# A change to a kernel

A Trainium2 kernel in raw Bass. Each change is traced through the code before it is run; then its result is given, and at the end why.

## The inputs

From the reference program:

~~~python
kernel_name = 'mk_metaformer_d1_conv_nchw2048_r4_ada68d'
_drawn_inputs = setup_inputs
def setup_inputs(seed: int=0):
    np.random.seed(seed)
    _w = jnp.asarray
    def _rec_inputs():
        import jax
        import jax.numpy as jnp
        _gk = jax.random.key(seed)
        x = -7.109e-05 + 0.9999 * jax.random.normal(jax.random.fold_in(_gk, 1), (8, 512, 16, 16), jnp.float32)
        return x
    x = _rec_inputs()
    def _L0_conv_setup():
        import jax, jax.numpy as jnp
        import numpy as np
        BN_EPS = 1e-05
        key = jax.random.key(seed)
        k1, k2 = jax.random.split(key)
        B, C, H, W = (8, 512, 16, 16)
        x = jax.random.normal(k1, (B, C, H, W), dtype=jnp.float32)
        cfc_w = jax.random.normal(k2, (C, 3), dtype=jnp.float32) * 0.1
        bn_w = jnp.ones((C,), dtype=jnp.float32)
        bn_b = jnp.zeros((C,), dtype=jnp.float32)
        return {'x': x, 'cfc_w': cfc_w, 'bn_w': bn_w, 'bn_b': bn_b}
    _L0_conv_all = _L0_conv_setup()
    _L0_conv_in = {k: v for k, v in _L0_conv_all.items() if k in ('cfc_w', 'bn_w', 'bn_b')}
    del _L0_conv_all
    def _L0_ffn_setup():
        import jax, jax.numpy as jnp
        import numpy as np
        def _glu(x, wg, wu, wd):
            return jax.nn.silu(x @ wg) * (x @ wu) @ wd
        key = jax.random.key(seed)
        ks = jax.random.split(key, 8)
        B, S, H, I, E = (4, 512, 512, 512, 8)
        s = 0.02
        return {'hidden_states': jax.random.normal(ks[0], (B, S, H), jnp.float32), 'router_w': jax.random.normal(ks[1], (E, H), jnp.float32) * s, 'w1': jax.random.normal(ks[2], (E, H, I), jnp.float32) * s, 'v1': jax.random.normal(ks[3], (E, H, I), jnp.float32) * s, 'w2': jax.random.normal(ks[4], (E, I, H), jnp.float32) * s, 'shared_gate': jax.random.normal(ks[5], (I, H), jnp.float32) * s, 'shared_up': jax.random.normal(ks[6], (I, H), jnp.float32) * s, 'shared_down': jax.random.normal(ks[7], (H, I), jnp.float32) * s}
    _L0_ffn_all = _L0_ffn_setup()
    _L0_ffn_in = {k: v for k, v in _L0_ffn_all.items() if k in ('router_w', 'w1', 'v1', 'w2', 'shared_gate', 'shared_up', 'shared_down')}
    del _L0_ffn_all
    return {'x': x, 'L0_conv_cfc_w': _L0_conv_in['cfc_w'], 'L0_conv_bn_w': _L0_conv_in['bn_w'], 'L0_conv_bn_b': _L0_conv_in['bn_b'], 'L0_ffn_router_w': _L0_ffn_in['router_w'], 'L0_ffn_w1': _L0_ffn_in['w1'], 'L0_ffn_v1': _L0_ffn_in['v1'], 'L0_ffn_w2': _L0_ffn_in['w2'], 'L0_ffn_shared_gate': _L0_ffn_in['shared_gate'], 'L0_ffn_shared_up': _L0_ffn_in['shared_up'], 'L0_ffn_shared_down': _L0_ffn_in['shared_down']}
def setup_inputs(seed=0):
    import zlib
    import numpy as np
    out = dict(_drawn_inputs(seed))
    spreads = {'L0_conv_bn_w': (1.0, 0.6), 'L0_conv_bn_b': (0.0, 0.522)}
    factors = {'L0_ffn_router_w': 2.829, 'L0_ffn_w1': 2.685}
    for name, (base, spread) in spreads.items():
        noise = np.random.default_rng([zlib.crc32(name.encode()), seed]).standard_normal(out[name].shape)
        drawn = base * np.exp(spread * noise) if base else spread * noise
        out[name] = jnp.asarray(drawn.astype(out[name].dtype))
    for name, factor in factors.items():
        out[name] = (out[name] * factor).astype(out[name].dtype)
    return out
~~~

## The kernel

This version passes the check below. Parts that the changes do not touch are left out, as marked.

~~~python
from contextlib import ExitStack
import concourse.bass as bass
from concourse import mybir
F32 = mybir.dt.float32
F32R = mybir.dt.float32r
BF16 = mybir.dt.bfloat16
I32 = mybir.dt.int32
U32 = mybir.dt.uint32
ALU = mybir.AluOpType
ACT = mybir.ActivationFunctionType
AX_X = mybir.AxisListType.X
ds = bass.ds
P = 128
# ... lines 14 to 16 left out
BIG = 2.0 ** 100
MEAN, STD, MAX = range(3)
GATE, UP, DOWN = range(3)
HI, LO = range(2)
RING = 4
SEARCH_FROM, SEARCH_TO = -24.0, 24.0
# ... lines 23 to 28 stand in the diff
FLAG_COL, COLS = 12, 16
def program(nc, B, x_tok, conv_par, router, weights, xn_d, z_d, out):
    T, C = x_tok.shape
    TPB = T // B
    NT = T // P
    KC = C // P
    E = router.shape[1] // KC
# ... lines 36 to 44 stand in the diff
        def ps(name, shape, dt=F32):
            return ctx.enter_context(nc.psum_tensor(name, shape, dt))
        def sem(name):
            return ctx.enter_context(nc.semaphore(name))
        x_sb = sb("x_sb", [P, NT, C])
        w_parts = sb("w_parts", [P, 2, 3, 2, KC, C], F32R)
        w_raw = sb("w_raw", [P, 3, KC, C])
        xT = sb("xT", [P, RING, 2, KC, P], F32R)
        tiles = sb("tiles", [P, RING, C])
        hidden = sb("hidden", [P, 2, C])
        hT = sb("hT", [P, 2, 2, KC, P], F32R)
        diag = sb("diag", [P, 2, C], F32R)
        scratch = sb("scratch", [P, 2176])
        xg = tiles
        zg = x_sb[:, 0:RING, :]
        ident = sb("ident", [P, P])
        ones = sb("ones", [P, P])
# ... lines 62 to 69 stand in the diff
        pidx = sb("pidx", [P, 2])
        tile_start = sb("tile_start", [P, NT])
# ... lines 72 to 79 stand in the diff
        bn_parts = sb("bn_parts", [P, 4, 6])
        tok_mv = sb("tok_mv", [P, NT, 2])
        tok_rstd = sb("tok_rstd", [P, NT])
        tok_shift = sb("tok_shift", [P, NT])
# ... lines 84 to 98 stand in the diff
        slotinfo = sb("slotinfo", [P, 3, NB])
        tokidx = sb("tokidx", [P, NB], U32)
        scatidx = sb("scatidx", [P, NB], U32)
        rtmp = tiles[:, :, :].rearrange("p a c -> p (a c)")
        tab = scratch[0:1, 1024:1024 + (NB + 1) * COLS].bitcast(I32).rearrange("p (b c) -> p b c", c=COLS)
        GU = ps("GU", [P, 4, C])
        th = ps("th", [P, C])
        tx = ps("tx", [P, C])
        yb = ps("yb", [P, C])
        mb = ps("mb", [P, C])
        x_in = [sem(f"x_in{b}") for b in range(B)]
        conv_in = sem("conv_in")
        router_in = sem("router_in")
        w_in = [sem(f"w_in{k}") for k in range(3)]
        whi = sem("whi")
        wlo = sem("wlo")
        dve_own = sem("dve_own")
        pool_own = sem("pool_own")
        iotas = sem("iotas")
        consts = sem("consts")
# ... lines 119 to 121 left out
        aT_ready = sem("aT_ready")
        bank_measured = sem("bank_measured")
# ... lines 124 to 139 stand in the diff
        diag_ready = sem("diag_ready")
        gates_spread = sem("gates_spread")
# ... lines 142 to 150 left out
        xn_out = [sem(f"xn_out{u}") for u in range(RING)]
        tx_done = sem("tx_done")
# ... lines 153 to 175 left out
        slots_ready = sem("slots_ready")
        tables = sem("tables")
# ... lines 178 to 189 stand in the diff
            return buf[:, ds(t, 1), :].rearrange("p a c -> p (a c)")
        def chosen_flat():
            at = 2 * NT * E + 2 * NT
            return rtmp[:, at:at + NT * E // 2].bitcast(BF16)
# ... lines 194 to 220 left out
        def _(sp):
            def load_w(q, k):
                src = weights[q, k] if isinstance(q, int) else weights[ds(q, 1), k, :, :].rearrange("a p n -> (a p) n")
                sp.dma_start(w_raw[:, k, :, :].rearrange("p k c -> p (k c)"), src).then_inc(w_in[k], 16)
            xv = x_tok.rearrange("(b t p) c -> b p t c", p=P, t=2)
            for b in range(B):
                sp.dma_start(x_sb[:, 2 * b:2 * b + 2, :], xv[b]).then_inc(x_in[b], 16)
            sp.dma_start(conv[:, :], conv_par).then_inc(conv_in, 16)
            sp.dma_start(router_w[:, :, :], router.rearrange("p (k e) -> p k e", k=KC)).then_inc(router_in, 16)
            for k in range(3):
                load_w(0, k)
            for k in range(3):
                sp.wait_ge(wlo, k + 1)
                load_w(1, k)
            def store_xn(t, u):
                sp.wait_ge(xn_ready, t + 1)
                sp.dma_start(xn_d[ds(t * P, P), :], tiles[:, u, :]).then_inc(xn_out[u], 16)
            def store_z(t):
                sp.wait_ge(y_used, t + 1)
# ... lines 240 to 246 stand in the diff
            for k in range(3):
                if k == DOWN:
                    for t in range(NT - RING, NT - 1):
                        store_z(t)
                sp.wait_ge(wlo, 3 + k + 1)
                load_w(2, k)
            store_z(NT - 1)
            with sp.Fori(3, NSETS) as q:
                for k in range(3):
                    sp.wait_ge(wlo, q * 3 + (k - 2))
                    load_w(q, k)
        @block.gpsimd
        def _(pool):
            n_own = [0]
            def own(ins):
                n_own[0] += 1
                ins.then_inc(pool_own, 1)
                pool.wait_ge(pool_own, n_own[0])
            pool.iota(iota_i[:, :], pattern=[[1, P]], base=0, channel_multiplier=0).then_inc(iotas, 1)
            pool.iota(pidx_i[:, :], pattern=[[0, 2]], base=0, channel_multiplier=1).then_inc(iotas, 1)
            pool.memset(powers[:, 0, :], -0.5).then_inc(consts, 1)
            pool.memset(powers[:, 1, :], 0.5).then_inc(consts, 1)
            pool.memset(powers[:, 2, :], -1.0).then_inc(consts, 1)
# ... lines 270 to 293 stand in the diff
                r, m = tok_rstd[:, 2 * b:2 * b + 2], tok_shift[:, 2 * b:2 * b + 2]
                pool.tensor_scalar(m, tok_mv[:, 2 * b:2 * b + 2, 0], -1.0, None, ALU.mult).then_inc(pool_own, 1)
                n_own[0] += 1
                own(pool.tensor_scalar(r, tok_mv[:, 2 * b:2 * b + 2, 1], LN_C_EPS, None, ALU.add))
                own(pool.tensor_tensor(r, r, powers[:, 0, 0:2], ALU.pow))
                pool.tensor_tensor(m, m, r, ALU.mult).then_inc(rstd_a, 1)
            def channel_std(b):
                pool.wait_ge(squares, 2 * (b + 1))
                own(pool.tensor_scalar(z[:, b, 2:4], z[:, b, 2:4], 1.0 / (TPB - 1), None, ALU.mult))
                pool.wait_ge(bank_measured, 2 * b + 1)
                own(pool.tensor_scalar(z[:, b, 0:2], stats[:, b, 0:2, STD], float(TPB) / (TPB - 1), None, ALU.mult))
                pool.tensor_tensor(stats[:, b, :, STD], z[:, b, :], powers[:, 1, 0:KC], ALU.pow).then_inc(std_done, 1)
            for b in range(B):
                token_rstd(b)
                if b >= 2:
                    channel_std(b - 2)
# ... lines 310 to 320 stand in the diff
                if not (isinstance(b, int) and b == 0):
                    pool.wait_ge(gates_spread, b * 2 + (part - 1))
                src = parts[:, b, :] if isinstance(b, int) else parts[:, ds(b, 1), :].rearrange("p a k -> p (a k)")
                pool.tensor_tensor(diag[:, part, :].rearrange("p (k c) -> p k c", k=KC),
                                   ident[:, :].unsqueeze(1).to_broadcast([P, KC, P]),
                                   src.unsqueeze(2).to_broadcast([P, KC, P]), ALU.mult).then_inc(diag_ready, 1)
            def rstd_tile(t, u):
                pool.wait_ge(stats_b, t + 1)
                r = x1_rstd[:, u:u + 1]
                pool.tensor_tensor(r, x1_mv[:, u, 1:2], eps[:, 0:1], ALU.add).then_inc(x1_eps, 1)
# ... lines 331 to 335 left out
            spread_diag(1, HI)
            spread_diag(1, LO)
            rstd_tile(0, 0)
            rstd_tile(1, 1)
            spread_diag(2, HI)
# ... lines 341 to 347 stand in the diff
                        for part in (HI, LO):
                            spread_diag(j * 2 + (3 + u // 2), part)
            split_lo(1, GATE)
# ... lines 351 to 368 left out
            for u in range(RING):
                pool.wait_ge(xn_out[u], 16 * (NT // RING))
            pool.wait_ge(tx_done, NT)
# ... lines 372 to 380 left out
            def fetch_x(b):
                pool.wait_ge(tx_done, NT + b - RING + 1)
# ... lines 383 to 406 left out
        def _(act):
            def split_hi(raw, hi):
                act.activation(hi, raw, ACT.Copy).then_inc(whi, 1)
            act.wait_ge(consts, N_CONSTS)
            act.activation(warm[:, 0:1], eps[:, 0:1], ACT.Sigmoid).then_inc(warmed, 1)
            def token_norm(b):
# ... lines 413 to 415 left out
                for t in (2 * b, 2 * b + 1):
                    act.activation(tiles[:, t % RING, :], x_sb[:, t, :], ACT.Identity, bias=tok_shift[:, t:t + 1],
                                   scale=tok_rstd[:, t:t + 1]).then_inc(a_ready, 1)
            def channel_squares(b):
                aT = GU[:, 2 * (b % 2) + 1, :].rearrange("p (k t) -> p k t", t=TPB)
                junk = scratch[:, P:P + 8 * TPB].rearrange("p (a i k t) -> p a i k t", a=2, i=2, k=2)
# ... lines 422 to 424 left out
                for k in range(2):
                    act.activation(junk[:, b % 2, 0, k, :], aT[:, k, :], ACT.Copy, scale=-1.0 / TPB,
                                   accum_out=neg_mean[:, b, k:k + 1]).then_inc(means, 1)
                act.wait_ge(means, 2 * (b + 1))
                for k in range(2):
                    act.activation(junk[:, b % 2, 1, k, :], aT[:, k, :], ACT.Square, bias=neg_mean[:, b, k:k + 1],
                                   accum_out=z[:, b, 2 + k:3 + k]).then_inc(squares, 1)
            token_norm(0)
            token_norm(1)
            for b in range(B):
# ... lines 435 to 465 stand in the diff
                act.wait_ge(tx_done, n + 1)
                act.activation(xT[:, slot, HI, :, :], tx[:, :].rearrange("p (k t) -> p k t", k=KC), ACT.Copy).then_inc(xhi, 1)
            def silu_gate(n, parity):
                act.wait_ge(g_done, n + 1)
                act.activation(hidden[:, parity, :], gu(parity, GATE), ACT.Silu).then_inc(silu, 1)
            def h_hi(n, parity):
                act.wait_ge(th_done, n + 1)
                act.activation(hT[:, parity, HI, :, :], th[:, :].rearrange("p (k t) -> p k t", k=KC), ACT.Copy).then_inc(hhi, 1)
            norm_a(0, 0)
            norm_a(1, 1)
            norm_a(2, 2)
            norm_a(3, 3)
            act.activation(warm[:, 1:2], eps[:, 0:1], ACT.Silu).then_inc(warmed, 1)
            x_hi(0, 0)
            x_hi(1, 1)
# ... lines 481 to 493 stand in the diff
            x_hi(NT, 0)
            h_hi(NT - 1, 1)
            silu_gate(NT, 0)
            x_hi(NT + 1, 1)
            for k in (GATE, UP):
                act.wait_ge(w_in[k], 16 * 3)
                act.wait_ge(u_done, NT)
                split_hi(w_raw[:, k, :, :], w_parts[:, 0, k, HI, :, :])
            def next_set(entries):
                other, first, loaded, _, *due = entries
                for k in range(3):
                    with act.If(due[k] > 0):
                        act.wait_ge(w_in[k], loaded)
                        act.wait_ge(y_done if k == DOWN else u_done, first + NT)
                        split_hi(w_raw[:, k, :, :], w_parts[:, ds(other, 1), k, HI, :, :].rearrange("p a k c -> p (a k) c"))
            def step(b, u, j, base):
# ... lines 510 to 514 left out
            def last(b, u, j, base):
# ... lines 516 to 520 left out
        def _(dve):
            n_own = [0]
            def note(ins):
                n_own[0] += 1
                ins.then_inc(dve_own, 1)
            def settle():
                dve.wait_ge(dve_own, n_own[0])
            def own(ins):
                note(ins)
                settle()
            dve.wait_ge(iotas, 2)
            dve.tensor_scalar(pidx_i[:, 1:2], pidx_i[:, 1:2], TPART - 1, None, ALU.bitwise_and).then_inc(dve_own, 1)
            n_own[0] += 1
            own(dve.tensor_copy(iota_f[:, :], iota_i[:, :]))
            own(dve.tensor_copy(pidx[:, :], pidx_i[:, :]))
# ... lines 536 to 547 stand in the diff
                    dve.wait_ge(x_in[tokens], 16)
                    for h in range(2):
                        note(dve.bn_stats(bn_parts[:, h, :], x_sb[:, 2 * tokens + h, :]))
                if channels is not None:
                    aT = GU[:, 2 * (channels % 2):2 * (channels % 2) + 2, :].rearrange("p a (h t) -> p a h t", t=TPB)
# ... lines 553 to 560 left out
                if channels is not None:
                    for k in range(2):
                        note(dve.bn_aggr(stats[:, channels, k, 0:2], bn_parts[:, 2 + k, :]))
                    dve.tensor_reduce(stats[:, channels, 0:2, MAX], aT[:, 0, :, :], AX_X, ALU.max).then_inc(bank_measured, 1)
                    dve.wait_ge(squares, 2 * (channels + 1))
                    dve.tensor_reduce(stats[:, channels, 2:4, MAX], aT[:, 1, :, :], AX_X, ALU.max).then_inc(bank_measured, 1)
                settle()
            for b in range(B + 2):
                measure(b if b < B else None, b - 2 if b >= 2 else None)
            dve.wait_ge(consts, N_CONSTS)
            note(dve.tensor_copy(ones_r[:, :], ones[:, :]))
# ... lines 572 to 621 stand in the diff
            own(dve.tensor_tensor(stats_tmp[:, :, :], stats_f, cw, ALU.mult))
            own(dve.tensor_reduce(z[:, :, :], stats_tmp[:, :, :].rearrange("p b (k s) -> p b k s", s=3), AX_X, ALU.add))
            bnw = conv[:, 3 * KC:4 * KC].unsqueeze(1).to_broadcast([P, B, KC])
            bnb = conv[:, 4 * KC:5 * KC].unsqueeze(1).to_broadcast([P, B, KC])
            own(dve.scalar_tensor_tensor(out=z[:, :, :], in0=z[:, :, :], scalar=-1.0 / (1.0 + BN_EPS) ** 0.5, in1=bnw, op0=ALU.mult, op1=ALU.mult))
            dve.tensor_tensor(z[:, :, :], z[:, :, :], bnb, ALU.subtract).then_inc(z_ready, 1)
            def gate_tile(t, u, batch):
# ... lines 629 to 631 left out
                dve.tensor_tensor(buf, buf, mb[:, :], ALU.mult).then_inc(gate_used, 1)
                dve.wait_ge(gate_used, t + 1)
                dve.tensor_tensor(xt, xt, buf, ALU.add).then_inc(x1_ready, 1)
# ... lines 635 to 640 left out
            def norm_tile(t, u):
                dve.wait_ge(rstd_b, t + 1)
                dve.tensor_scalar(tiles[:, u, :], tile_of(x_sb, t), x1_mv[:, u, 0:1], x1_rstd[:, u:u + 1], ALU.subtract, ALU.mult).then_inc(xn_ready, 1)
            def x_lo(n, slot):
                dve.wait_ge(xhi, n + 1)
                dve.tensor_tensor(xT[:, slot, LO, :, :], tx[:, :].rearrange("p (k t) -> p k t", k=KC),
                                  xT[:, slot, HI, :, :].bitcast(F32), ALU.subtract).then_inc(xlo, 1)
            def keep_logits(t, u):
                dve.wait_ge(logits, t + 1)
                dve.tensor_copy(logit_parts[:, t, :] if isinstance(t, int) else tile_of(logit_parts, t), th[:, 0:2 * E]).then_inc(logits_used, 1)
            def h_lo(n, parity):
                dve.wait_ge(hhi, n + 1)
                dve.tensor_tensor(hT[:, parity, LO, :, :], th[:, :].rearrange("p (k t) -> p k t", k=KC),
                                  hT[:, parity, HI, :, :].bitcast(F32), ALU.subtract).then_inc(hlo, 1)
            def gated(n, parity):
                dve.wait_ge(silu, n + 1)
                dve.wait_ge(u_done, n + 1)
                dve.tensor_tensor(hidden[:, parity, :], hidden[:, parity, :], gu(parity, UP), ALU.mult).then_inc(hid_ready, 1)
            def add_shared(t):
                dve.wait_ge(y_done, t + 1)
                xt = tile_of(x_sb, t)
                dve.tensor_tensor(xt, xt, yb[:, :], ALU.add).then_inc(y_used, 1)
# ... lines 663 to 674 left out
            keep_logits(1, 1)
            x_lo(3, 3)
# ... lines 677 to 683 stand in the diff
                    gate_tile(t, u, j * 2 + (2 + u // 2))
                    norm_tile(t, u)
# ... lines 686 to 690 left out
            def carve(space, at, *widths):
                cuts = [at + sum(widths[:i]) for i in range(len(widths) + 1)]
                return [space[:, i:j] for i, j in zip(cuts, cuts[1:])]
            def by_tile(v):
                return v.rearrange("p (t e) -> p t e", e=E)
# ... lines 696 to 702 stand in the diff
            field = field.bitcast(BF16).rearrange("p (t f) -> p t f", f=FIELDS)
            blk = blk.bitcast(BF16).rearrange("p (t b) -> p t b", b=NB)
            inblk, sel = slot_matrices()
            sel = sel.rearrange("p t (f b) -> p t f b", f=FIELDS)
            inT = [P, NT, E]
            def choose():
                dve.wait_ge(logits_used, NT)
                for u in range(RING):
                    dve.wait_ge(xn_out[u], 16 * (NT // RING))
                own(dve.tensor_tensor(L, logit_parts[:, :, 0:E], logit_parts[:, :, E:2 * E], ALU.add))
                own(dve.tensor_reduce(mx, L, AX_X, ALU.max))
                dve.tensor_scalar(route_w[:, :], mx, -1.0, None, ALU.mult).then_inc(w_ready, 1)
# ... lines 715 to 718 left out
                dve.tensor_tensor(chosen, best.unsqueeze(2).to_broadcast(inT), rev, ALU.is_equal).then_inc(chosen_ready, 1)
            def place():
# ... lines 721 to 735 left out
                dve.tensor_tensor(inblk, iota_f[:, :].unsqueeze(1).to_broadcast([P, NT, P]),
                                  slot_bj[:, 1, :].unsqueeze(2).to_broadcast([P, NT, P]), ALU.is_equal).then_inc(sel_ready, 1)
# ... lines 738 to 752 left out
            def slot_tables():
# ... lines 754 to 764 left out
                dve.tensor_tensor(wgt, wgt, S[:, 3, :], ALU.add).then_inc(slots_ready, 1)
# ... lines 766 to 781 left out
            def block_table():
# ... lines 783 to 802 left out
                note(dve.tensor_copy(tab[0:1, 0:NB, 0:TOTAL_COL + 1], ft[:, :, 0:TOTAL_COL + 1]))
                own(dve.tensor_copy(tab[0:1, 0:NB, OTHER_COL:FLAG_COL + 3], ft[:, :, OTHER_COL:FLAG_COL + 3]))
                dve.engine_nop().then_inc(tables, 1)
            def next_set(entries, ks):
# ... lines 807 to 813 stand in the diff
            def add_routed(n, b, u, count):
                dve.wait_ge(y_done, n + 1)
                dve.wait_ge(zg_in[u], count)
                dve.scalar_tensor_tensor(out=zg[:, u, :], in0=yb[:, :], scalar=slotinfo[:, 2, ds(b, 1)], in1=zg[:, u, :],
                                         op0=ALU.mult, op1=ALU.add).then_inc(y_used, 1)
# ... lines 819 to 839 left out
            def step(b, u, j, base):
# ... lines 841 to 847 left out
            def last(b, u, j, base):
# ... lines 849 to 854 left out
        def _(pe):
            pe.wait_ge(consts, N_CONSTS)
            for b in range(B):
                if b >= 2:
                    pe.wait_ge(bank_measured, 2 * (b - 1))
                    pe.wait_ge(squares, 2 * (b - 1))
                aT = GU[:, 2 * (b % 2):2 * (b % 2) + 2, :].rearrange("p a (h t) -> p (a h) t", t=TPB)
                for h in range(2):
                    t = 2 * b + h
                    pe.wait_ge(a_ready, t + 1)
# ... lines 865 to 882 stand in the diff
                for part in (HI, LO):
                    pe.wait_ge(diag_ready, b * 2 + (1 + part))
                    mm = pe.matmul(mb[:, :], ones_r[:, :], diag[:, part, :], start=(part == HI), stop=(part == LO))
                    mm.then_inc(gates_spread, 1)
            def transpose_x(n, src):
                if not (isinstance(n, int) and n == 0):
                    pe.wait_ge(xlo, n)
                for k in range(KC):
                    last = pe.transpose(tx[:, k * P:(k + 1) * P], src[:, k * P:(k + 1) * P], ident[:, :])
                last.then_inc(tx_done, 1)
            def transpose_h(n, parity):
                pe.wait_ge(hid_ready, n + 1)
                for k in range(KC):
                    last = pe.transpose(th[:, k * P:(k + 1) * P], hidden[:, parity, k * P:(k + 1) * P], ident[:, :])
                last.then_inc(th_done, 1)
            def product(dst, left, q, k):
                i = 0
                for kc in range(KC):
                    for lp, wp in ((HI, HI), (HI, LO), (LO, HI)):
                        last = pe.matmul(dst, left[:, lp, kc, :], wset(q, k, wp, kc), start=(i == 0), stop=(i == 3 * KC - 1))
                        i += 1
                return last
            def gate_product(n, slot, parity, q, before):
                pe.wait_ge(wlo, before + 1)
                pe.wait_ge(xlo, n + 1)
                product(gu(parity, GATE), xT[:, slot], q, GATE).then_inc(g_done, 1)
            def up_product(n, slot, parity, q, before):
                pe.wait_ge(wlo, before + 2)
                product(gu(parity, UP), xT[:, slot], q, UP).then_inc(u_done, 1)
            def down_product(n, parity, q, before):
                pe.wait_ge(wlo, before + 3)
                pe.wait_ge(hlo, n + 1)
                product(yb[:, :], hT[:, parity], q, DOWN).then_inc(y_done, 1)
            def route(t, slot):
# ... lines 917 to 919 left out
                for kc in range(KC):
                    for lp in (HI, LO):
                        last = pe.matmul(th[:, 0:2 * E], xT[:, slot, lp, kc, :], router_parts[:, kc, :, :].rearrange("p h e -> p (h e)"),
                                         start=(kc == 0 and lp == HI), stop=(kc == KC - 1 and lp == LO))
                last.then_inc(logits, 1)
# ... lines 925 to 936 left out
            prepare(3)
            up_product(0, 0, 0, 0, 0)
# ... lines 939 to 945 stand in the diff
                    pe.wait_ge(logits_used, n + RING)
                    transpose_h(n, u % 2)
                    up_product(n + 1, (u + 1) % RING, (u + 1) % 2, 0, 0)
                    pe.wait_ge(xn_ready, n + RING + 1)
                    transpose_x(n + RING, tiles[:, u, :])
# ... lines 951 to 954 left out
            def rank():
# ... lines 956 to 962 left out
                for i in range(NT):
                    last = pe.matmul(mb[:, COUNTS], ones_bf[:, :], oh[:, i * E:(i + 1) * E], start=(i == 0), stop=(i == NT - 1))
                last.then_inc(rank_done, 1)
            def fill_slots():
                inblk, sel = slot_matrices()
                pe.wait_ge(sel_ready, 1 + FIELDS)
                for i in range(NT):
                    last = pe.matmul(mb[:, SLOTS], inblk[:, i, :], sel[:, i, :], start=(i == 0), stop=(i == NT - 1))
                last.then_inc(slots_done, 1)
# ... lines 972 to 995 left out
            def step(b, u, j, base):
                n = b + NT
                ahead = (u + 2) % RING
# ... lines 999 to 1005 left out
            def last(b, u, j, base):
# ... lines 1007 to 1011 left out
def kernel(x, L0_conv_cfc_w, L0_conv_bn_w, L0_conv_bn_b, L0_ffn_router_w, L0_ffn_w1, L0_ffn_v1, L0_ffn_w2,
# ... lines 1013 to 1017 left out
    batch, chans, height, width = x.shape
    kc = chans // P
# ... lines 1020 to 1031 left out
    ins = [nc.dram_tensor(n, a.shape, F32, kind="ExternalInput").ap() for n, a in arrays.items()]
# ... lines 1033 to 1039 left out
~~~

## The check

Each version is built for the chip and then run in the instruction-level simulator with its race detector on. The run must end, and the outputs must be finite and agree with the reference within bounds. A version can fail by a data race, a semaphore race, a deadlock, NaN or inf, wrong values, a read of memory that it has not written, or a refusal by the build. The simulator fills memory that was never written with NaN and refuses most reads of bytes that still belong to an earlier tile.

## Change 1, to the kernel above

~~~diff
--- before.py
+++ after.py
@@ -23,6 +23,9 @@
 SEARCH_STEPS = 7
 N_CONSTS = 13
 FIELDS = 6
+TPART = 16
+BY_ACT = 768
+BY_COPY = 8
 SLOT_COL, READY_COL, SLOT2_COL, READY2_COL = range(4)
 TOTAL_COL = 4
 OTHER_COL, FIRST_COL, LOADED_COL, BEFORE_COL = range(8, 12)
@@ -36,9 +39,8 @@
     NSETS = weights.shape[0]
     NB = -(-(NT + E - 1) // RING) * RING
     NV = 3 * C
-    TPART = P // B
     SURE = (NT - 1) // RING * RING
-    assert C == 512 and KC == 4 and TPB == 2 * P and NSETS == E + 1 and E == 8
+    assert TPART * B == P and C == 512 and KC == 4 and TPB == 2 * P and NSETS == E + 1 and E == 8
     with ExitStack() as ctx:
         def sb(name, shape, dt=F32):
             return ctx.enter_context(nc.sbuf_tensor(name, shape, dt))
@@ -62,8 +64,8 @@
         ones_r = sb("ones_r", [P, P], F32R)
         ones_bf = sb("ones_bf", [P, P], BF16)
         upper = sb("upper", [P, P], BF16)
-        same_batch = sb("same_batch", [P, B, TPART])
-        batch_pick = sb("batch_pick", [P, B])
+        same_batch = sb("same_batch", [P, B, TPART], BF16)
+        others = hidden[:, 0, 0:P].rearrange("p (b r) -> p b r", b=B)
         iota_f = sb("iota_f", [P, P])
         iota_i = scratch[:, 0:P].bitcast(I32)
         pidx_i = sb("pidx_i", [P, 2], I32)
@@ -72,8 +74,7 @@
         rev8 = sb("rev8", [P, E])
         powers = sb("powers", [P, 4, B * KC])
         eps = sb("eps", [P, 1])
-        room = sb("room", [P, 1])
-        steps = sb("steps", [P, 2, SEARCH_STEPS])
+        steps = sb("steps", [P, SEARCH_STEPS])
         conv = sb("conv", [P, KC * 5])
         router_w = sb("router_w", [P, KC, E])
         router_parts = sb("router_parts", [P, KC, 2, E], F32R)
@@ -84,15 +85,17 @@
         x1_mv = sb("x1_mv", [P, RING, 2])
         x1_rstd = sb("x1_rstd", [P, RING])
         neg_mean = sb("neg_mean", [P, B, KC // 2])
-        stats = sb("stats", [P, B, KC, 3])
-        count_junk = xT[:, :, :, :, :].rearrange("p r i k t -> p (r i k t)")[:, 0:NV]
+        stats_rows = sb("stats_rows", [P, B, TPART])
+        stats_f = stats_rows[:, :, 0:KC * 3]
+        stats = stats_f.rearrange("p b (k s) -> p b k s", s=3)
         stats_tmp = tiles[:, 3, 0:B * KC * 3].rearrange("p (b s) -> p b s", b=B)
         z = sb("z", [P, B, KC])
         gates_hi = sb("gates_hi", [P, B + 1, KC], F32R)
         gates = sb("gates", [P, B + 1, KC])
         search = sb("search", [P, 16])
-        sign_sum = sb("sign_sum", [P, 2])
-        med_diag = sb("med_diag", [P, B])
+        sign_sum = sb("sign_sum", [P, 1])
+        counts_bf = sb("counts_bf", [P, 2], BF16)
+        slice_junk = hidden[:, 1, 0:2 * P].rearrange("p (a c) -> p a c", a=2)
         warm = sb("warm", [P, 2])
         logit_parts = sb("logit_parts", [P, NT, 2 * E])
         route_w = sb("route_w", [P, NT])
@@ -124,16 +127,20 @@
         means = sem("means")
         squares = sem("squares")
         std_done = sem("std_done")
+        means_kept = sem("means_kept")
         spread_ready = sem("spread_ready")
+        spread_act = sem("spread_act")
         v_ready = sem("v_ready")
         thr_ready = sem("thr_ready")
-        pen_ready = sem("pen_ready")
-        v1_counted = sem("v1_counted")
         sign_summed = sem("sign_summed")
-        signs = sem("signs")
         below = sem("below")
         n_below = sem("n_below")
-        med_diag_ready = sem("med_diag_ready")
+        least_ready = sem("least_ready")
+        least_spread = sem("least_spread")
+        v1_counted = sem("v1_counted")
+        n_upto_v1 = sem("n_upto_v1")
+        median_ready = sem("median_ready")
+        whi_first = sem("whi_first")
         medians_ready = sem("medians_ready")
         z_ready = sem("z_ready")
         g_ready = sem("g_ready")
@@ -178,12 +185,18 @@
         RANKS, COUNTS = slice(0, NT * E), slice(NT * E, NT * E + E)
         SLOTS = slice(COUNTS.stop, COUNTS.stop + FIELDS * NB)
         block = ctx.enter_context(nc.Block())
+        def tally(i):
+            return (yb, mb)[i % 2][:, i:i + 1]
         def gu(parity, which):
             return GU[:, 2 * parity + which, :]
         def wset(q, k, part, kc):
             if isinstance(q, int):
                 return w_parts[:, q, k, part, kc, :]
             return w_parts[:, ds(q, 1), k, part, kc, :].rearrange("p a c -> p (a c)")
+        def stats_columns(of, to):
+            return stats_rows[:, :, of:to].rearrange("p b s -> p s b").unsqueeze(3).to_broadcast([P, to - of, B, TPART])
+        def spread_rows(of, to):
+            return scratch[:, of * P:to * P].rearrange("p (s b r) -> p s b r", s=to - of, b=B)
         def tile_of(buf, t):
             if isinstance(t, int):
                 return buf[:, t, :]
@@ -240,7 +253,7 @@
                 sp.dma_start(z_d[ds(t * P, P), :], tile_of(x_sb, t)).then_inc(z_out, 16)
             for t in range(RING):
                 store_xn(t, t)
-            with sp.Fori(0, NT // RING - 1) as j:
+            for j in range(NT // RING - 1):
                 for u in range(RING):
                     store_xn(j * RING + (RING + u), u)
                     store_z(j * RING + u)
@@ -270,24 +283,25 @@
             pool.memset(powers[:, 3, :], 2.718281828459045).then_inc(consts, 1)
             pool.memset(eps[:, :], LN_T_EPS).then_inc(consts, 1)
             pool.memset(ones[:, :], 1.0).then_inc(consts, 1)
-            pool.memset(room[:, :], NV // 2 - 0.5 - C / 2).then_inc(consts, 1)
+            pool.memset(stats_rows[:, :, KC * 3:TPART], BIG).then_inc(consts, 1)
             pool.memset(ones_bf[:, :], 1.0).then_inc(consts, 1)
             pool.memset(gates[:, B, :], 0.0).then_inc(consts, 1)
             pool.memset(ident[:, :], 0.0).then_inc(pool_own, 1)
-            pool.memset(batch_pick[:, :], 0.0).then_inc(pool_own, 1)
+            pool.memset(others[:, :, :], 0.0).then_inc(pool_own, 1)
             pool.memset(same_batch[:, :, :], 1.0).then_inc(pool_own, 1)
             n_own[0] = 3
             own(pool.memset(upper[:, :], 1.0))
             pool.affine_select(out=ident[:, :], in_=ident[:, :], compare_op=ALU.not_equal, fill=1.0, base=0,
                                pattern=[[-1, P]], channel_multiplier=1).then_inc(consts, 1)
-            pool.affine_select(out=batch_pick[:, :], in_=batch_pick[:, :], compare_op=ALU.not_equal, fill=1.0, base=0,
-                               pattern=[[-TPART, B]], channel_multiplier=1).then_inc(consts, 1)
             pool.affine_select(out=upper[:, :], in_=upper[:, :], compare_op=ALU.is_gt, fill=0.0, base=0,
                                pattern=[[1, P]], channel_multiplier=-1).then_inc(consts, 1)
-            own(pool.affine_select(out=same_batch[:, :, :], in_=same_batch[:, :, :], compare_op=ALU.is_ge, fill=0.0, base=0,
-                                   pattern=[[-TPART, B], [0, TPART]], channel_multiplier=1))
-            pool.affine_select(out=same_batch[:, :, :], in_=same_batch[:, :, :], compare_op=ALU.is_ge, fill=0.0,
-                               base=TPART - 1, pattern=[[TPART, B], [0, TPART]], channel_multiplier=-1).then_inc(consts, 1)
+            def in_batch(compare, fill, base, step, tile):
+                return pool.affine_select(out=tile[:, :, :], in_=tile[:, :, :], compare_op=compare, fill=fill, base=base,
+                                          pattern=[[step, B], [0, TPART]], channel_multiplier=-1 if step > 0 else 1)
+            own(in_batch(ALU.is_ge, 0.0, 0, -TPART, same_batch))
+            in_batch(ALU.is_ge, 0.0, TPART - 1, TPART, same_batch).then_inc(consts, 1)
+            own(in_batch(ALU.is_ge, BIG, 0, -TPART, others))
+            in_batch(ALU.is_ge, BIG, TPART - 1, TPART, others).then_inc(consts, 1)
             pool.wait_ge(consts, N_CONSTS)
             def token_rstd(b):
                 pool.wait_ge(stats_a, b + 1)
@@ -310,11 +324,15 @@
             channel_std(B - 2)
             channel_std(B - 1)
             def split_lo(q, k):
-                pool.wait_ge(whi, 3 * q + k + 1)
+                pool.wait_ge(whi, 3 * (q - 1) + k + 1)
                 pool.tensor_tensor(w_parts[:, q % 2, k, LO, :, :], w_raw[:, k, :, :], w_parts[:, q % 2, k, HI, :, :].bitcast(F32),
                                    ALU.subtract).then_inc(wlo, 1)
             for k in range(3):
-                split_lo(0, k)
+                for kc in range(KC):
+                    pool.wait_ge(whi_first, k * KC + kc + 1)
+                    low = pool.tensor_tensor(w_parts[:, 0, k, LO, kc, :], w_raw[:, k, kc, :],
+                                             w_parts[:, 0, k, HI, kc, :].bitcast(F32), ALU.subtract)
+                low.then_inc(wlo, 1)
             pool.wait_ge(g_ready, 2)
             def spread_diag(b, part):
                 parts = gates_hi[:, :, :].bitcast(F32) if part == HI else gates
@@ -341,7 +359,7 @@
             spread_diag(2, LO)
             rstd_tile(2, 2)
             rstd_tile(3, 3)
-            with pool.Fori(0, NT // RING - 1) as j:
+            for j in range(NT // RING - 1):
                 for u in range(RING):
                     rstd_tile(j * RING + (RING + u), u)
                     if u % 2 == 1:
@@ -435,31 +453,34 @@
                 channel_squares(b)
                 if b + 2 < B:
                     token_norm(b + 2)
-            def first_hi(q, k):
-                act.wait_ge(w_in[k], 16 * (q + 1))
-                split_hi(w_raw[:, k, :, :], w_parts[:, q, k, HI, :, :])
+            def first_hi(c):
+                k, kc = divmod(c, KC)
+                if kc == 0:
+                    act.wait_ge(w_in[k], 16)
+                act.activation(w_parts[:, 0, k, HI, kc, :], w_raw[:, k, kc, :], ACT.Copy).then_inc(whi_first, 1)
+            act.wait_ge(means_kept, 1)
+            act.wait_ge(std_done, B)
+            act.wait_ge(bank_measured, 2 * B)
+            act.activation(spread_rows(BY_COPY, KC * 3), stats_columns(BY_COPY, KC * 3), ACT.Copy).then_inc(spread_act, 1)
+            sign_junk = scratch[:, P:P + BY_ACT]
+            V_act = GU[:, :, :].rearrange("p a c -> p (a c)")[:, 2 * C:2 * C + BY_ACT]
+            act.wait_ge(v_ready, 1)
             for i in range(SEARCH_STEPS):
                 act.wait_ge(thr_ready, i + 1)
-                act.activation(tiles[:, 3, :], GU[:, 2, :], ACT.Sign, bias=search[:, 3:4], scale=-1.0,
+                act.activation(sign_junk, V_act, ACT.Sign, bias=search[:, 3:4], scale=-1.0,
                                accum_out=sign_sum[:, 0:1]).then_inc(sign_summed, 1)
-                act.wait_ge(sign_summed, i + 1)
-                act.activation(sign_sum[:, 1:2], sign_sum[:, 0:1], ACT.Identity, bias=room[:, 0:1], scale=-0.5).then_inc(signs, 1)
-                if i < 3:
-                    first_hi(0, i)
-            for k in range(2):
-                first_hi(1, k)
-            act.wait_ge(pen_ready, 2)
-            act.activation(count_junk, scratch[:, 0:NV], ACT.Copy, scale=1.0 / BIG, accum_out=search[:, 5:6]).then_inc(v1_counted, 1)
-            first_hi(1, DOWN)
+                first_hi(i)
+            for c in range(SEARCH_STEPS, 3 * KC):
+                first_hi(c)
             act.wait_ge(z_ready, 1)
             act.activation(gates[:, 0:B, :], z[:, :, :], ACT.Sigmoid, scale=-1.0).then_inc(g_ready, 1)
             act.wait_ge(g_ready, 1)
             act.activation(gates_hi[:, :, :], gates[:, :, :], ACT.Copy).then_inc(g_ready, 1)
             def norm_a(t, u):
                 act.wait_ge(z_ready, 1)
-                if not isinstance(t, int):
-                    act.wait_ge(xn_out[u], (t - u) * 4)
-                    act.wait_ge(tx_done, t - 3)
+                if t >= RING:
+                    act.wait_ge(xn_out[u], 16 * (t // RING))
+                    act.wait_ge(tx_done, t - RING + 1)
                 bias, scale = (v[:, t:t + 1] if isinstance(t, int) else v[:, ds(t, 1)] for v in (tok_shift, tok_rstd))
                 act.activation(tiles[:, u, :], tile_of(x_sb, t), ACT.Identity, bias=bias, scale=scale).then_inc(a_again, 1)
             def x_hi(n, slot):
@@ -481,13 +502,16 @@
             x_hi(2, 2)
             silu_gate(0, 0)
             x_hi(3, 3)
-            with act.Fori(0, NT // RING - 1) as j:
-                for u in range(RING):
-                    n = j * RING + u
-                    norm_a(n + RING, u)
-                    h_hi(n, u % 2)
-                    silu_gate(n + 1, (u + 1) % 2)
-                    x_hi(n + RING, u)
+            for n in range(NT - RING):
+                u = n % RING
+                norm_a(n + RING, u)
+                h_hi(n, u % 2)
+                silu_gate(n + 1, (u + 1) % 2)
+                x_hi(n + RING, u)
+                if n in (2, 4, 6):
+                    k = n // 2 - 1
+                    act.wait_ge(w_in[k], 16 * 2)
+                    split_hi(w_raw[:, k, :, :], w_parts[:, 1, k, HI, :, :])
             for n in range(NT - RING, NT - 1):
                 h_hi(n, n % 2)
                 silu_gate(n + 1, (n + 1) % 2)
@@ -536,12 +560,9 @@
             dve.tensor_scalar(tile_start[:, :], iota_f[:, 0:NT], float(P), None, ALU.mult).then_inc(dve_own, 1)
             dve.tensor_scalar(rev8[:, :], iota_f[:, 0:E], -1.0, float(E), ALU.mult, ALU.add).then_inc(dve_own, 1)
             n_own[0] += 2
-            width = SEARCH_TO - SEARCH_FROM
-            for i in range(SEARCH_STEPS):
-                step = width / (TPART + 1) ** (i + 1)
-                dve.memset(steps[:, 0, i:i + 1], step).then_inc(dve_own, 1)
-                dve.tensor_scalar(steps[:, 1, i:i + 1], pidx[:, 1:2], 1.0, step, ALU.add, ALU.mult).then_inc(dve_own, 1)
-                n_own[0] += 2
+            step_of = [(SEARCH_TO - SEARCH_FROM) / (TPART + 1) ** (i + 1) for i in range(SEARCH_STEPS)]
+            for i, step in enumerate(step_of):
+                note(dve.tensor_scalar(steps[:, i:i + 1], pidx[:, 1:2], 1.0, step, ALU.add, ALU.mult))
             own(dve.memset(search[:, 0:1], SEARCH_FROM))
             def measure(tokens, channels):
                 if tokens is not None:
@@ -572,50 +593,54 @@
             dve.wait_ge(router_in, 16)
             own(dve.tensor_copy(router_parts[:, :, HI, :], router_w[:, :, :]))
             dve.tensor_tensor(router_parts[:, :, LO, :], router_w[:, :, :], router_parts[:, :, HI, :].bitcast(F32), ALU.subtract).then_inc(router_ready, 1)
-            spread_in = scratch[:, 0:NV].rearrange("p (s b r) -> p s b r", s=KC * 3, b=B)
             dve.wait_ge(means, 2 * B)
-            own(dve.tensor_scalar(stats[:, :, 2:4, MEAN], neg_mean[:, :, :], -1.0, None, ALU.mult))
-            dve.wait_ge(bank_measured, 2 * B)
+            dve.tensor_scalar(stats[:, :, 2:4, MEAN], neg_mean[:, :, :], -1.0, None, ALU.mult).then_inc(means_kept, 1)
             dve.wait_ge(std_done, B)
-            stats_f = stats[:, :, :, :].rearrange("p b k s -> p b (k s)")
-            dve.tensor_copy(spread_in, stats_f.rearrange("p b s -> p s b").unsqueeze(3).to_broadcast([P, KC * 3, B, TPART])).then_inc(spread_ready, 1)
-            V = GU[:, 0:3, :].rearrange("p a c -> p (a c)")
+            dve.wait_ge(means_kept, 1)
+            dve.tensor_copy(spread_rows(0, BY_COPY), stats_columns(0, BY_COPY)).then_inc(spread_ready, 1)
+            low, cnt, thr, v1, m2, cand, ahead = (search[:, i:i + 1] for i in (0, 1, 3, 4, 6, 7, 8))
+            by_dve = NV - BY_ACT
+            V = GU[:, :, :].rearrange("p a c -> p (a c)")
+            V_dve, slices = V[:, 0:by_dve], V[:, by_dve:by_dve + P]
+            junk = tiles[:, 0:3, :].rearrange("p a c -> p (a c)")[:, 0:by_dve]
+            dve.tensor_scalar(thr, low, steps[:, 0:1], None, ALU.add).then_inc(thr_ready, 1)
             dve.wait_ge(v_ready, 1)
-            low, cnt, ind, thr, v1, c1, m2, cand, ahead = (search[:, i:i + 1] for i in range(9))
-            junk = tiles[:, 0:3, :].rearrange("p a c -> p (a c)")
-            V2 = GU[:, 0:2, :].rearrange("p a c -> p (a c)")
-            junk2 = tiles[:, 0:2, :].rearrange("p a c -> p (a c)")
-            dve.tensor_tensor(thr, low, steps[:, 1, 0:1], ALU.add).then_inc(thr_ready, 1)
             dve.wait_ge(thr_ready, 1)
             for i in range(SEARCH_STEPS):
-                own(dve.tensor_scalar(junk2, V2, thr, 0.0, ALU.is_le, ALU.add, accum_out=cnt))
+                own(dve.tensor_scalar(junk, V_dve, thr, float((BY_ACT + 1 - NV) / 2), ALU.is_le, ALU.add, accum_out=cnt))
+                dve.wait_ge(sign_summed, i + 1)
+                dve.tensor_scalar(counts_bf[:, 0:1], cnt, -2.0, sign_sum[:, 0:1], ALU.mult, ALU.is_gt).then_inc(below, 1)
+                if i:
+                    own(dve.scalar_tensor_tensor(out=low, in0=tally(i - 1), scalar=step_of[i - 1], in1=low, op0=ALU.mult, op1=ALU.add))
                 if i + 1 < SEARCH_STEPS:
-                    note(dve.tensor_tensor(ahead, low, steps[:, 1, i + 1:i + 2], ALU.add))
-                dve.wait_ge(signs, i + 1)
-                dve.tensor_tensor(ind, cnt, sign_sum[:, 1:2], ALU.is_lt).then_inc(below, 1)
-                settle()
-                dve.wait_ge(n_below, i + 1)
-                if i + 1 < SEARCH_STEPS:
-                    dve.scalar_tensor_tensor(out=thr, in0=yb[:, 0:1], scalar=steps[:, 0, i:i + 1], in1=ahead, op0=ALU.mult,
+                    own(dve.tensor_scalar(ahead, low, steps[:, i + 1:i + 2], None, ALU.add))
+                    dve.wait_ge(n_below, i + 1)
+                    dve.scalar_tensor_tensor(out=thr, in0=tally(i), scalar=step_of[i], in1=ahead, op0=ALU.mult,
                                              op1=ALU.add).then_inc(thr_ready, 1)
                     dve.wait_ge(thr_ready, i + 2)
-                own(dve.scalar_tensor_tensor(out=low, in0=yb[:, 0:1], scalar=steps[:, 0, i:i + 1], in1=low, op0=ALU.mult, op1=ALU.add))
-            pen = scratch[:, 0:NV]
-            def least(outside, bound, least):
-                dve.tensor_scalar(pen, V, bound, BIG, outside, ALU.mult).then_inc(pen_ready, 1)
-                dve.wait_ge(pen_ready, 1 if bound is low else 2)
-                own(dve.tensor_tensor_reduce(junk, V, pen, 1.0, 3e38, ALU.add, ALU.min, least))
-            least(ALU.is_lt, low, v1)
-            least(ALU.is_le, v1, m2)
+            dve.wait_ge(n_below, SEARCH_STEPS)
+            own(dve.scalar_tensor_tensor(out=low, in0=tally(SEARCH_STEPS - 1), scalar=step_of[-1], in1=low,
+                                         op0=ALU.mult, op1=ALU.add))
+            pen, folded = slice_junk[:, 0, :], slice_junk[:, 1, :]
+            others_f = hidden[:, 0, 0:P]
+            def least_of_batch(n, least, mine):
+                dve.tensor_tensor_reduce(folded, slices, pen, 1.0, 3e38, ALU.add, ALU.min, mine).then_inc(least_ready, 1)
+                dve.wait_ge(least_spread, n)
+                own(dve.tensor_tensor_reduce(folded, tx[:, (n - 1) * P:n * P], others_f, 1.0, 3e38, ALU.add, ALU.min, least))
+            own(dve.tensor_scalar(pen, slices, low, BIG, ALU.is_lt, ALU.mult))
+            least_of_batch(1, v1, search[:, 9:10])
+            dve.tensor_scalar(pen, slices, v1, 0.0, ALU.is_le, ALU.add, accum_out=counts_bf[:, 1:2]).then_inc(v1_counted, 1)
             dve.wait_ge(v1_counted, 1)
-            own(dve.tensor_scalar(cand, c1, NV // 2 + 0.5, BIG, ALU.is_lt, ALU.mult))
-            own(dve.tensor_tensor(cand, cand, v1, ALU.add))
-            own(dve.tensor_tensor(m2, m2, cand, ALU.min))
-            own(dve.tensor_tensor(m2, m2, v1, ALU.add))
-            dve.tensor_scalar(med_diag[:, :], batch_pick[:, :], m2, 0.5, ALU.mult, ALU.mult).then_inc(med_diag_ready, 1)
+            own(dve.tensor_scalar(pen, pen, BIG, None, ALU.mult))
+            least_of_batch(2, m2, search[:, 10:11])
+            dve.wait_ge(n_upto_v1, 1)
+            own(dve.tensor_scalar(cand, tally(SEARCH_STEPS), NV // 2 + 0.5, BIG, ALU.is_lt, ALU.mult))
+            own(dve.tensor_scalar(cand, cand, v1, m2, ALU.add, ALU.min))
+            dve.tensor_scalar(cand, cand, v1, 0.5, ALU.add, ALU.mult).then_inc(median_ready, 1)
             dve.wait_ge(medians_ready, 1)
             cw = conv[:, 0:KC * 3].unsqueeze(1).to_broadcast([P, B, KC * 3])
-            own(dve.tensor_tensor(stats_tmp[:, :, :], stats_f, yb[:, 8:8 + B].unsqueeze(2).to_broadcast([P, B, KC * 3]), ALU.subtract))
+            medians = tx[:, 2 * P:3 * P].rearrange("p (b r) -> p b r", b=B)[:, :, 0:1]
+            own(dve.tensor_tensor(stats_tmp[:, :, :], stats_f, medians.to_broadcast([P, B, KC * 3]), ALU.subtract))
             own(dve.tensor_tensor(stats_f, stats_tmp[:, :, :], stats_tmp[:, :, :], ALU.mult))
             own(dve.tensor_tensor(stats_f, stats_f, stats_tmp[:, :, :], ALU.mult))
             dve.wait_ge(conv_in, 16)
@@ -677,7 +702,7 @@
             gated(0, 0)
             keep_logits(2, 2)
             keep_logits(3, 3)
-            with dve.Fori(0, NT // RING - 1) as j:
+            for j in range(NT // RING - 1):
                 for u in range(RING):
                     n = j * RING + u
                     t = n + RING
@@ -696,7 +721,7 @@
             TE = NT * E
             L, score, mx, best, chosen, rank, first_slot, cmp, slot, slot_i, slot_bj, field, wrest, blk = carve(
                 rtmp, 0, TE, TE, NT, NT, TE // 2, TE, E, TE, NT, 2 * NT, 2 * NT, NT * FIELDS // 2, NT, NT * NB // 2)
-            nblk, end, first = carve(stats[:, :, :, :].rearrange("p b k s -> p (b k s)"), 0, E, E, E)
+            nblk, end, first = carve(stats_rows[:, :, :].rearrange("p b r -> p (b r)"), 0, E, E, E)
             L, score, rank, chosen = (by_tile(v) for v in (L, score, rank, chosen.bitcast(BF16)))
             cmp = cmp.rearrange("p (e t) -> p e t", e=E)
             slot_i, slot_bj = (v.rearrange("p (a t) -> p a t", a=2) for v in (slot_i.bitcast(I32), slot_bj))
@@ -807,7 +832,7 @@
                 other, _, _, before, *due = entries
                 for k in ks:
                     with dve.If(due[k] > 0):
-                        dve.wait_ge(whi, before + (k + 4))
+                        dve.wait_ge(whi, before + (k + 1))
                         dve.wait_ge(wlo, before + (k + 3))
                         lo, hi = (w_parts[:, ds(other, 1), k, part, :, :].rearrange("p a k c -> p (a k) c") for part in (LO, HI))
                         dve.tensor_tensor(lo, w_raw[:, k, :, :], hi.bitcast(F32), ALU.subtract).then_inc(wlo, 1)
@@ -865,18 +890,32 @@
                     for k in range(KC):
                         last = pe.transpose(aT[:, k, h * P:(h + 1) * P], tiles[:, t % RING, k * P:(k + 1) * P], ident[:, :])
                 last.then_inc(aT_ready, 1)
-            spread_in = scratch[:, 0:NV].rearrange("p (s r) -> p s r", s=KC * 3)
-            pe.wait_ge(spread_ready, 1)
+            pe.wait_ge(means_kept, 1)
+            pe.wait_ge(std_done, B)
             pe.wait_ge(bank_measured, 2 * B)
-            V = GU[:, 0:3, :].rearrange("p a c -> p (a c)")
+            V = GU[:, :, :].rearrange("p a c -> p (a c)")
             for s in range(KC * 3):
-                last = pe.transpose(V[:, s * P:(s + 1) * P], spread_in[:, s, :], ident[:, :])
-            last.then_inc(v_ready, 1)
+                at = s * P if s * P < NV - BY_ACT else 2 * C + s * P - (NV - BY_ACT)
+                if s == 0:
+                    pe.wait_ge(spread_ready, 1)
+                if s == BY_COPY:
+                    pe.wait_ge(spread_act, 1)
+                pe.transpose(V[:, at:at + P], scratch[:, s * P:(s + 1) * P], ident[:, :])
+            pe.transpose(V[:, NV - BY_ACT:NV - BY_ACT + P], stats_rows[:, :, :].rearrange("p b r -> p (b r)"), ident[:, :]).then_inc(v_ready, 1)
+            mates = same_batch[:, :, :].rearrange("p b r -> p (b r)")
             for i in range(SEARCH_STEPS):
                 pe.wait_ge(below, i + 1)
-                pe.matmul(yb[:, 0:1], same_batch[:, :, :].rearrange("p b r -> p (b r)"), search[:, 2:3], start=True, stop=True).then_inc(n_below, 1)
-            pe.wait_ge(med_diag_ready, 1)
-            pe.matmul(yb[:, 8:8 + B], ones[:, :], med_diag[:, :], start=True, stop=True).then_inc(medians_ready, 1)
+                pe.matmul(tally(i), mates, counts_bf[:, 0:1], start=True, stop=True).then_inc(n_below, 1)
+            def to_all(to, column):
+                return pe.transpose(tx[:, to * P:(to + 1) * P], search[:, column:column + 1].to_broadcast([P, P]), ident[:, :])
+            pe.wait_ge(least_ready, 1)
+            to_all(0, 9).then_inc(least_spread, 1)
+            pe.wait_ge(v1_counted, 1)
+            pe.matmul(tally(SEARCH_STEPS), mates, counts_bf[:, 1:2], start=True, stop=True).then_inc(n_upto_v1, 1)
+            pe.wait_ge(least_ready, 2)
+            to_all(1, 10).then_inc(least_spread, 1)
+            pe.wait_ge(median_ready, 1)
+            to_all(2, 7).then_inc(medians_ready, 1)
             def spread_gate(b):
                 if not (isinstance(b, int) and b == 0):
                     pe.wait_ge(gate_used, 2 * b if isinstance(b, int) else b * 2)
@@ -939,7 +978,7 @@
             route(2, 2)
             spread_gate(2)
             route(3, 3)
-            with pe.Fori(0, NT // RING - 1) as j:
+            for j in range(NT // RING - 1):
                 for u in range(RING):
                     n = j * RING + u
                     gate_product(n + 1, (u + 1) % RING, (u + 1) % 2, 0, 0)
~~~

### Trace

1. Hunks in order.
- Constants `TPART`=16, `BY_ACT`=768, `BY_COPY`=8; the assert gains `TPART * B == P`.
- `same_batch` becomes BF16; `others` aliases `hidden[:, 0, 0:P]`; `batch_pick`, `room` go; `steps` becomes [P,7].
- `stats` becomes a view of `stats_rows` [P,8,16]; new `counts_bf` (BF16) and `slice_junk` in `hidden[:, 1, 0:256]`.
- New semaphores; `tally(i)` alternates `yb` and `mb`; `stats_columns`, `spread_rows`.
- `Fori` loops on SP, Pool, ACT, DVE, PE become Python loops.
- Pool: new memsets and selects; set-0 low split by chunk on `whi_first`; `whi` rebased by 3.
- ACT: spread copy, Sign over `V_act`, chunked `first_hi`, set-1 high split moved into the tile loop.
- DVE: search and median rewritten; `next_set` waits on `whi` rebased.
- PE: new V layout, tally matmuls, `to_all` transposes into `tx`.

2. `consts` count. Powers 4, eps, ones, the `stats_rows` memset, `ones_bf`, `gates` give 9; `ident`, `upper`, `same_batch`, `others` give 13 = `N_CONSTS`. `pool_own` gets three increments before `n_own[0] = 3`, and `own(upper)` waits for 4.

3. `whi` and `wlo`. Set 0 no longer increments `whi`, so set 1 gives 1..3. `split_lo(1, GATE)` waits `3*0+0+1`=1, met by the split at n=2. Set 2 gives 4..6. The DVE wait drops from `k + 4` to `k + 1`, the same shift of 3. Pool increments `wlo` once per k, on the kc=3 subtraction only. Are chunks 0..2 done by then? The Trainium skill, "GPSIMD Engine Reference", gives each core its own 16 partitions in FIFO order, so each core finishes earlier chunks first. `first_hi` runs c=0..6 in the search and 7..11 after it, 12 increments, and Pool's last wait is 2*4+3+1=12.

4. Can the set-1 split at n=2,4,6 hang? It needs `w_in[k]` at 32, and SP loads set 1 after `wlo` k+1, before any `store_xn`; that `wlo` depends only on `whi_first`, already issued. Pool runs `split_lo(1, GATE)` after its loop, and its loop does not need `whi`. `w_raw` is reloaded for set 2 only after `wlo` reaches 3+k+1. Other users of `whi` lie in left-out lines, among them 351 to 368.

5. `norm_a` for t≥4. The old wait `(t - u) * 4` equals `16 * (t // RING)`: t=5 gives 16, t=15 gives 48. `t - 3` equals `t - RING + 1`. The integer guards in `spread_diag` and `transpose_x` skip only index 0, and the loop indices start at 3 and 4.

6. V layout. For s=0..5, `at` = 0..640 (banks 0 and 1, up to column 768). For s=6..11, `at` = 1024..1664, ending at 1792 (banks 2 and 3). `slices` is 768..896 in bank 1. DVE reads banks 0 and 1, ACT reads 1024..1792, so the two never share a bank. Rows 6 and 7 come from DVE's copy (`spread_ready`, waited at s=0), rows 8..11 from ACT's (`spread_act`, waited at s=8). Both readers wait on `v_ready`, attached to the last transpose; matmuls complete in program order. Earlier readers of GU are closed by `bank_measured` 16 and, through `std_done`, by `squares`.

7. Scratch reuse. ACT's copy writes columns 1024..1536, overlapping the `junk` of `channel_squares` (128..2176); `act.wait_ge(std_done, B)` implies `squares` 16. DVE's copy to 0..1024 waits on the same. `sign_junk` (128..896) is written after `v_ready`, when PE has read scratch. DVE's copy has no `bank_measured` wait for its own MAX reduces. Does another line order them? The `own(...)` on the router copy waits for a later DVE instruction on an in-order queue, and the copy then follows two more waits.

8. Search arithmetic. The is_le sum with seed (769−1536)/2 = −383.5 gives cnt = c_dve − 383.5, assuming the second scalar seeds the accumulation; the Trainium skill does not say how it enters `accum_out`. Sign sum is 2·c_act − 768. The test −2·cnt > sign_sum reads 767 − 2c_dve > 2c_act − 768, so c_total < 767.5, matching the old `NV // 2 - 0.5`. The immediate −2.0 with an fp32 pointer scalar is legal.

9. Search ordering, trips 0, 1, 6. `sign_sum` is rewritten after `thr_ready` i+2, which follows `n_below` i+1, which follows `below` i+1, attached to its reader. `counts_bf[:, 0:1]` is rewritten after `n_below` was waited on. At trip 1 DVE reads `tally(0)` in `yb` while PE writes `tally(1)` in `mb`; PE next writes `yb` after `below` 3, later than the owned read. `thr` is overwritten after ACT's read through `sign_summed`. `low` at trip i adds `tally(i-1)` before `ahead` is formed, so `thr` = low_i + steps[i+1] + tally(i)·step_i, as before. `tally(7)` in `mb` is written after `v1_counted`, well after the last `mb` read of `tally(5)`.

10. Median. Partition b·16+r of `slices` holds stat r of batch b; rows 12..15 hold BIG, never counted and never the minimum. Twelve rows of 128 give 1536 values. `others` is 0 inside the batch and BIG outside, as both selects fill outside. The `tx` reads in `least_of_batch` wait on `least_spread`; PE's second write to `tx` follows `least_ready` 2, after the owned read of the first. `medians` picks column b·16, the batch's value.

11. The count up to v1: `accum_out=counts_bf[:, 1:2]`, a BF16 destination for a sum of 128 flags. The values 0..128 are exact in bf16. The op is still an add-accumulation into a 2-byte dtype, and every accumulator in the passing code (`cnt`, `neg_mean`, `z`, `sign_sum`) is fp32. Nothing in the printed lines marks low precision as allowed, and the check names a builder refusal for low-precision accumulation. Would this line draw it? The Trainium skill does not say; its page on DVE scalar operands mentions only an int32 rejection for accumulator reads. The suspicion stays open and would strike at build time.

12. Remaining operands. The broadcast `[P, P]` transpose input with step 0 is new to PE, and the Trainium skill does not say whether it is allowed. The bf16 matmul has both operands bf16 with fp32 output. SBUF use shrinks by 224 bytes a partition. `hidden` is next written by `silu_gate(0, 0)`, after ACT's wait on `z_ready`.

13. Weighing. Counts, banks and arithmetic close in steps 2 to 10. Two build-time risks remain: the BF16 accumulator output of step 11 and, lower, the step-0 transpose input. A refusal would come before any simulation and on every schedule. The forecast is a refusal over the BF16 `accum_out`, with a pass as the main alternative.

Verdict before the run: the build refuses it (chance of passing: 38 in 100).

### Result

The version passed the check. It also gave the right result on a Trainium2 chip.

## Why change 1 passed

A near version failed with a data race:

~~~text
PsumBankConflict: PSUM bank conflict (core 0): DVE READ(GU) and the earlier Activation READ(GU) both use PSUM bank 1, partitions 0-31, and nothing orders them: the earlier instruction is Activation instruction #51 and engine DVE is only synchronized with Activation instructions through #50.
Prior Instruction I-1007 : ACT Activation wait:S[thr_ready]>=1 out=[dt.float32@scratch_set+128:[[2176, 128], [1, 768]], dt.float32@sign_sum_set:[[1, 128], [1, 1]]] in=[dt.float32@GU_set+768:[[2048, 128], [1, 768]], dt.float32@search_set+3:[[16, 128], [1, 1]], -1, 0] func=ActivationFunctionType.Sign  update:S[sign_summed]++1
[cut]
~~~

From that version to this one (the hunks that bear on the fault; 4 others are left out):

~~~diff
--- before.py
+++ after.py
@@ -462,5 +464,5 @@
             act.activation(spread_rows(BY_COPY, KC * 3), stats_columns(BY_COPY, KC * 3), ACT.Copy).then_inc(spread_act, 1)
             sign_junk = scratch[:, P:P + BY_ACT]
-            V_act = GU[:, 0:3, :].rearrange("p a c -> p (a c)")[:, NV - BY_ACT:NV]
+            V_act = GU[:, :, :].rearrange("p a c -> p (a c)")[:, 2 * C:2 * C + BY_ACT]
             act.wait_ge(v_ready, 1)
             for i in range(SEARCH_STEPS):
@@ -599,5 +601,6 @@
             low, cnt, thr, v1, m2, cand, ahead = (search[:, i:i + 1] for i in (0, 1, 3, 4, 6, 7, 8))
             by_dve = NV - BY_ACT
-            V_dve = GU[:, 0:3, :].rearrange("p a c -> p (a c)")[:, 0:by_dve]
+            V = GU[:, :, :].rearrange("p a c -> p (a c)")
+            V_dve, slices = V[:, 0:by_dve], V[:, by_dve:by_dve + P]
             junk = tiles[:, 0:3, :].rearrange("p a c -> p (a c)")[:, 0:by_dve]
             dve.tensor_scalar(thr, low, steps[:, 0:1], None, ALU.add).then_inc(thr_ready, 1)
@@ -892,16 +894,17 @@
             pe.wait_ge(std_done, B)
             pe.wait_ge(bank_measured, 2 * B)
-            V = GU[:, 0:3, :].rearrange("p a c -> p (a c)")
+            V = GU[:, :, :].rearrange("p a c -> p (a c)")
             for s in range(KC * 3):
+                at = s * P if s * P < NV - BY_ACT else 2 * C + s * P - (NV - BY_ACT)
                 if s == 0:
                     pe.wait_ge(spread_ready, 1)
                 if s == BY_COPY:
                     pe.wait_ge(spread_act, 1)
-                pe.transpose(V[:, s * P:(s + 1) * P], scratch[:, s * P:(s + 1) * P], ident[:, :])
-            pe.transpose(GU[:, 3, 0:P], stats_rows[:, :, :].rearrange("p b r -> p (b r)"), ident[:, :]).then_inc(v_ready, 1)
+                pe.transpose(V[:, at:at + P], scratch[:, s * P:(s + 1) * P], ident[:, :])
+            pe.transpose(V[:, NV - BY_ACT:NV - BY_ACT + P], stats_rows[:, :, :].rearrange("p b r -> p (b r)"), ident[:, :]).then_inc(v_ready, 1)
             mates = same_batch[:, :, :].rearrange("p b r -> p (b r)")
             for i in range(SEARCH_STEPS):
                 pe.wait_ge(below, i + 1)
-                pe.matmul(yb[:, i:i + 1], mates, counts_bf[:, 0:1], start=True, stop=True).then_inc(n_below, 1)
+                pe.matmul(tally(i), mates, counts_bf[:, 0:1], start=True, stop=True).then_inc(n_below, 1)
             def to_all(to, column):
                 return pe.transpose(tx[:, to * P:(to + 1) * P], search[:, column:column + 1].to_broadcast([P, P]), ident[:, :])
~~~

The most fragile place is the search loop, where ACT's Sign and DVE's `is_le` count both start on `thr_ready` and read `GU` with nothing ordering them. The rule comes from the Trainium skill, "PSUM — Partial Sum Buffer": two engines on one bank and quadrant collide, reads against reads included, even on disjoint columns. A bank holds 512 fp32 columns.

In the near version `V_act` was `[:, NV - BY_ACT:NV]`, columns 768 to 1535, and `V_dve` was columns 0 to 767, so both lay in bank 1 (512 to 1023). The message agrees with the page: ACT's read at `GU_set+768` against a DVE read of `GU` in bank 1, likely the `V_dve` count, which the cut text does not print.

Here `V_act` is `[:, 2 * C:2 * C + BY_ACT]`, columns 1024 to 1791, banks 2 and 3. PE's `at` places rows 6 to 11 there, and `slices` moves to columns 768 to 895. DVE keeps banks 0 and 1. The Sign and count instructions are still unordered; only the bank split protects them.

`tally(i)` alternates `yb` and `mb`, so DVE's read of `tally(i - 1)`, which follows its `below` increment without waiting for PE, and PE's write of `tally(i)`, released by `below`, use different banks. A conflict there without it: not run.

The trace in hindsight. Step 11 raised "Would this line draw it?" about `accum_out=counts_bf[:, 1:2]` and left it open. Step 13 then forecast "a refusal over the BF16 `accum_out`". It assumed that a BF16 destination amounts to low-precision accumulation, with no printed line or skill page saying so. Step 11's claim that "the check names a builder refusal for low-precision accumulation" is false: the check lists only "a refusal by the build". The operand read is `slices`, fp32 in `GU`, the main output `pen` is fp32 in `hidden`, VectorE computes in fp32 internally, and step 11 itself found the counts 0 to 128 exact in bf16: that speaks for the values and does not say what the build accepts. An unknown of the builder outweighed the closed steps 2 to 10, among them step 6, which held the real risk. The step-0 transpose input of step 12 also stands in this passing version.

One correction: step 11's "every accumulator in the passing code (`cnt`, `neg_mean`, `z`, `sign_sum`)" omits `search[:, 5:6]` and the `tensor_tensor_reduce` results `v1` and `m2`, also fp32. Step 7's "two more waits" between the router copy's `own` and DVE's copy are three: `means`, `std_done` and `means_kept`. The other counts hold on recount.

To carry over. When a change splits one PSUM tensor between ScalarE and VectorE readers released by the same semaphore, convert each column range to banks of 512 fp32 and check that the sets are disjoint. A BF16 `accum_out` on a VectorE count of fp32 data built and ran here, so that dtype alone does not support a forecast of refusal.
